# A change to a kernel

A Trainium2 kernel in Tile. Each change is traced through the code before it is run; then its result is given, and at the end why.

## The kernel

This version passes the check below. Parts that the changes do not touch are left out, as marked.

~~~python
from contextlib import ExitStack
import concourse.bass as bass
import concourse.tile as tile
from concourse import mybir
from concourse._compat import with_exitstack
from concourse.masks import make_identity
F32 = mybir.dt.float32
BF16 = mybir.dt.bfloat16
F16 = mybir.dt.float16
I32 = mybir.dt.int32
AF = mybir.ActivationFunctionType
OP = mybir.AluOpType
AX = mybir.AxisListType
P = 128
ALPHA = 0.2
EPS = 1e-5
TILES = 35
GT = 5
PITCH = 36
CHUNK = 15
RUN = 72
KC = 5
def bcast(ap, parts=P):
    return bass.AP(tensor=ap.tensor, offset=ap.offset, ap=[[0, parts], *[list(x) for x in ap.ap]])
@with_exitstack
def kernel_body(ctx: ExitStack, tc: tile.TileContext, x, src, dst, w_heads, b_heads, a_heads,
# ... lines 27 to 29 left out
    N, F = x.shape
    E = src.shape[0]
    H, D = b_heads.shape
    HD = H * D
    R1 = HD + H
    R2 = F + 1
    NE = w1.shape[0]
    KF = F // P
    KH = HD // P
    NB = -(-N // P)
    LAST = N - (NB - 1) * P
    EP = 125
    EC = E // EP
    assert EP * EC == E
    CAP = TILES * P
    PIT = PITCH * P
    SLOTS = NB * PIT + E + RUN
    W = CHUNK * KC
    SEGS = EC // W
    assert SEGS * W == EC and 2 * NB <= P and RUN <= (PITCH - TILES) * P
    CB = 7
    assert NB % CB == 0
    tiles = [TILES] * NB
    mean_tiles = (E - N) * LAST // N + LAST
    tiles[NB - 1] = min(TILES, -(-(mean_tiles + 256) // (P * GT)) * GT)
    RBL = 3
    NCH = -(-NB // RBL)
    ZROW = NB * P
    dram = ctx.enter_context(tc.tile_pool(name="dram", bufs=1, space=bass.MemoryType.DRAM))
    srt = dram.tile([2 * SLOTS, 1], F16, name="srt")
    srow = dram.tile([NB * PIT], BF16, name="srow")
    tab1 = dram.tile([NB * P + 1, R1], F32, name="tab1")
# ... lines 62 to 76 stand in the diff
    nc.gpsimd.iota(iota_e, pattern=[[1, NE]], base=0, channel_multiplier=0, allow_small_or_imprecise_dtypes=True)
    zero = const.tile([1, R1], F32, name="zero")
    nc.vector.memset(zero, 0.0)
    nc.sync.dma_start(tab1[ZROW:, :], zero)
    nc.sync.dma_start(tab2[ZROW:, :], zero[:, :R2])
    dst_idx = [const.tile([P, RBL * PITCH], I32, name=f"dst_idx{c}") for c in range(NCH)]
    sloc = [const.tile([P, RBL * PITCH], F32, name=f"sloc{c}") for c in range(NCH)]
    over_i = const.tile([1, 1], I32, name="over_i")
    s1 = const.tile([P, NB, H], F32, name="s1")
    s2 = const.tile([P, NB, 1], F32, name="s2")
    sel1 = const.tile([P, NB, 3, H], BF16, name="sel1")
    sel2 = const.tile([P, NB, 3, 1], BF16, name="sel2")
    def pieces(pool, to, of, k):
        left = pool.tile([P, NB, k], F32, name=f"left{k}")
        nc.vector.tensor_copy(to[:, :, 0, :], of)
        nc.vector.tensor_sub(left, of, to[:, :, 0, :])
        nc.vector.tensor_copy(to[:, :, 1, :], left)
# ... lines 94 to 99 stand in the diff
    nc.sync.dma_start(src_i, src.rearrange("(p c) -> p c", p=EP))
    dst_i = sp.tile([EP, EC], I32, name="dst_i")
    nc.scalar.dma_start(dst_i, dst.rearrange("(p c) -> p c", p=EP))
    none = sp.tile([P, NB * PITCH], F16, name="none")
    nc.gpsimd.memset(none, 0.0)
    for i in range(2):
        nc.sync.dma_start(srt[i * SLOTS:i * SLOTS + NB * PIT, :].rearrange("(p c) k -> p (c k)", p=P), none)
    block_no = sp.tile([EP, NB, W], F16, name="block_no")
    nc.gpsimd.iota(block_no, pattern=[[1, NB], [0, W]], base=0, channel_multiplier=0,
                   allow_small_or_imprecise_dtypes=True)
    place_no = sp.tile([EP, RUN, W], F16, name="place_no")
    nc.gpsimd.iota(place_no, pattern=[[1, RUN], [0, W]], base=0, channel_multiplier=0,
                   allow_small_or_imprecise_dtypes=True)
    before = sp.tile([P, P], F16, name="before")
    nc.vector.tensor_scalar(before, iota_n, iota_p, None, op0=OP.is_gt)
    eye = sp.tile([P, P], F16, name="eye")
    nc.vector.tensor_copy(eye, ident)
    ones = sp.tile([P, P], F32, name="ones")
    nc.vector.memset(ones, 1.0)
    tmp = sp.tile([EP, EC], I32, name="tmp")
    tmp2 = sp.tile([EP, EC], I32, name="tmp2")
    dig = sp.tile([EP, EC], F16, name="dig")
    nc.vector.tensor_single_scalar(tmp, src_i, 7, op=OP.logical_shift_right)
    nc.vector.tensor_copy(dig, tmp)
    kept = sp.tile([EP, 2, EC], F16, name="kept")
    nc.vector.tensor_scalar(tmp, src_i, P - 1, 3, op0=OP.bitwise_and, op1=OP.logical_shift_left)
    nc.vector.tensor_single_scalar(tmp2, dst_i, 10, op=OP.logical_shift_right)
    nc.vector.scalar_tensor_tensor(kept[:, 0, :], tmp, 8.0, tmp2, op0=OP.add, op1=OP.add)
    nc.vector.tensor_single_scalar(tmp, dst_i, 1023, op=OP.bitwise_and)
# ... lines 129 to 133 left out
    for d in range(1, CHUNK):
        same = sw.tile([EP, SEGS, CHUNK - 1, KC], F16, name="same")
        nc.vector.tensor_tensor(same[:, :, d - 1:, :], digs[:, :, d:, :], digs[:, :, :CHUNK - d, :], op=OP.is_equal)
# ... lines 137 to 139 left out
    nc.vector.tensor_single_scalar(start, iota_p, float(NB), op=OP.is_ge)
    nc.vector.tensor_scalar_mul(start, start, float(SLOTS - NB * PIT))
    nc.vector.scalar_tensor_tensor(start, iota_p, float(PIT), start, op0=OP.mult, op1=OP.add)
# ... lines 143 to 145 left out
    def batches(n, of):
        return [(i, min(i + of, n)) for i in range(0, n, of)]
    for g in range(SEGS):
        cols = slice(g * W, (g + 1) * W)
        here = sw.tile([EP, NB, W], F16, name="here", bufs=1)
        for lo, hi in batches(NB, 25):
            nc.vector.tensor_tensor(here[:, lo:hi], dig[:, None, cols].to_broadcast([EP, hi - lo, W]),
                                    block_no[:, lo:hi], op=OP.is_equal)
        up_ps = bank("ps", "up_ps")
# ... lines 155 to 161 left out
        pos = bank("pt", "pos")
        for lo, hi in batches(NB, 10):
            mine = sw.tile([EP, 10, W], F16, name="mine", bufs=3)
            nc.vector.tensor_mul(
                mine[:, :hi - lo].rearrange("p b (j k) -> p b j k", j=CHUNK),
                here[:, lo:hi].rearrange("p b (j k) -> p b j k", j=CHUNK),
                up[:EP, lo:hi, None, :].to_broadcast([EP, hi - lo, CHUNK, KC]))
            for b in range(lo, hi):
                nc.tensor.matmul(pos[:EP, :W], eye[:EP, :EP], mine[:, b - lo, :], start=(b == 0), stop=(b == NB - 1))
        place = sw.tile([EP, W], F16, name="place")
        nc.vector.tensor_add(place, pos[:EP, :W], left[:, cols])
        slot = sw.tile([EP, RUN, W], F16, name="slot")
        for r0, r1 in batches(RUN, 36):
            nc.vector.tensor_tensor(slot[:, r0:r1], place[:, None, :].to_broadcast([EP, r1 - r0, W]),
                                    place_no[:, r0:r1], op=OP.is_equal)
        what = sw.tile([EP, B2, W], F16, name="what")
        for i in range(2):
            for lo, hi in batches(NB, 25):
                nc.vector.tensor_mul(what[:, i * NB + lo:i * NB + hi], here[:, lo:hi],
                                     kept[:, i, None, cols].to_broadcast([EP, hi - lo, W]))
        c0 = g * KC
        nc.vector.tensor_tensor_scan(end[:B2, 1 + c0:1 + c0 + KC], count[:B2, c0:c0 + KC], count[:B2, c0:c0 + KC],
                                     initial=end[:B2, c0:c0 + 1], op0=OP.add, op1=OP.max)
        to = sw.tile([P, KC], I32, name="to")
        nc.vector.tensor_copy(to[:B2], end[:B2, c0:c0 + KC])
        for k in range(KC):
            run_ps = bank("acc", "run_ps")
# ... lines 189 to 191 left out
            run = sw.tile([P, RUN], F16, name="run", bufs=4)
            nc.scalar.copy(run[:B2], run_ps[:B2, :RUN])
            nc.gpsimd.indirect_dma_start(
                out=srt, out_offset=bass.IndirectOffsetOnAxis(ap=to[:B2, k:k + 1], axis=0),
                in_=run[:B2], in_offset=None)
    most = sp.tile([P, 2], F32, name="most")
    nc.vector.tensor_reduce(most[:NB, :1], count[:NB], axis=AX.X, op=OP.max)
# ... lines 199 to 201 left out
    nc.vector.tensor_single_scalar(room, iota_p, float(NB - 1), op=OP.is_ge)
    nc.vector.tensor_scalar(room, room, float((tiles[NB - 1] - TILES) * P), float(CAP), op0=OP.mult, op1=OP.add)
    nc.vector.tensor_tensor(most[:NB, 1:], most[:NB, 1:], room[:NB], op=OP.is_gt)
    over_ps = bank("pt", "over_ps")
    nc.tensor.matmul(over_ps[:, :2], ones[:NB, :], most[:NB, :], start=True, stop=True)
    over = sp.tile([P, 1], F32, name="over")
    nc.vector.tensor_reduce(over, over_ps[:, :2], axis=AX.X, op=OP.max)
# ... lines 209 to 211 left out
    nc.vector.tensor_scalar(good, over, -1.0, 1.0, op0=OP.mult, op1=OP.add)
    with ExitStack() as hs:
        hp = hs.enter_context(tc.tile_pool(name="h_c", bufs=1))
        hw = hs.enter_context(tc.tile_pool(name="h_w", bufs=2))
        C1 = HD + 2 * H
        wt = hp.tile([P, KF, C1], F32, name="wt")
        nc.scalar.dma_start(wt[:, :, :HD], w_heads.rearrange("(k p) n -> p k n", p=P))
        bias = hp.tile([P, C1], F32, name="bias")
        nc.scalar.dma_start(bias[:, :HD], bcast(b_heads.rearrange("h d -> (h d)")))
        pr = hp.tile([P, H, D], F32, name="pr")
        for i, part in enumerate((a_heads[:, D:], a_heads[:, :D])):
            av = hp.tile([P, H, D], F32, name=f"a_{i}")
            nc.scalar.dma_start(av, bcast(part))
            to = slice(HD + i * H, HD + (i + 1) * H)
            for of in [wt[:, k, :] for k in range(KF)] + [bias]:
                nc.vector.tensor_mul(pr, of[:, :HD].rearrange("p (h d) -> p h d", h=H), av)
                nc.vector.tensor_reduce(of[:, to], pr, axis=AX.X, op=OP.add)
# ... lines 229 to 231 left out
        nc.vector.tensor_copy(rest, bias[:1, :])
# ... lines 233 to 239 left out
        for c0 in range(0, NB, CB):
            xc = hw.tile([P, CB, F], F32, name="xc")
            full = min(CB, N // P - c0)
            if full < CB:
                nc.gpsimd.memset(xc[:, full, :], 0.0)
                nc.sync.dma_start(xc[:LAST, full, :], x[(NB - 1) * P:, :])
            nc.sync.dma_start(xc[:, :full, :], x[c0 * P:(c0 + full) * P, :].rearrange("(b p) f -> p b f", p=P))
            st = hw.tile([P, CB, nc.vector.BN_STATS_DIM], F32, name="st")
            mv = hw.tile([P, CB, 2], F32, name="mv")
            for i in range(CB):
                nc.vector.bn_stats(st[:, i, :], xc[:, i, :])
# ... lines 251 to 256 left out
            nc.vector.scalar_tensor_tensor(shift, mv[:, :, 0], -1.0, rstd, op0=OP.mult, op1=OP.mult)
            for i in range(CB):
                b = c0 + i
                xn = hw.tile([P, F], F32, name="xn")
                nc.scalar.activation(xn, xc[:, i, :], AF.Identity, scale=rstd[:, i:i + 1], bias=shift[:, i:i + 1])
                pt = bank("pt", "pt")
                for k in range(KF):
                    nc.tensor.transpose(pt[:, k * P:(k + 1) * P], xn[:, k * P:(k + 1) * P], ident)
                xt = hw.tile([P, KF, P], F32, name="xt")
                nc.scalar.copy(xt.rearrange("p k n -> p (k n)"), pt[:, :F])
                ph = bank("acc", "ph")
                pk = bank("ps", "pk")
                nc.tensor.matmul(ph, ones3, b3[:, :HD], start=True, stop=False)
                for k in range(KF):
                    nc.tensor.matmul(ph, xt[:, k, :], wt[:, k, :HD], start=False, stop=(k == KF - 1))
                nc.tensor.matmul(pk[:, :2 * H], ones3, b3[:, HD:], start=True, stop=False)
                for k in range(KF):
                    nc.tensor.matmul(pk[:, :2 * H], xt[:, k, :], wt[:, k, HD:], start=False, stop=(k == KF - 1))
                row = hw.tile([P, R1], F32, name="row")
                nc.scalar.copy(row[:, :HD], ph)
                nc.scalar.copy(row[:, HD:], pk[:, :H])
                nc.scalar.copy(s1[:, b, :], pk[:, H:2 * H])
                nc.sync.dma_start(tab1[b * P:(b + 1) * P, :], row)
        nc.sync.dma_start(ssrc1.rearrange("(b p) h -> p b h", p=P), s1)
        pieces(hp, sel1, s1, H)
    for c in range(NCH):
        n = min(RBL, NB - c * RBL) * PITCH
        t0 = c * RBL * PIT
        got = sw.tile([P, 2, P], F16, name="got")
        for i in range(2):
            nc.sync.dma_start(got[:n, i, :], srt[i * SLOTS + t0:i * SLOTS + t0 + n * P, :].rearrange(
                "(t p) k -> t (p k)", p=P))
        num = sw.tile([P, P], I32, name="num")
        nc.vector.tensor_scalar_mul(num[:n], got[:n, 0, :], good[:n])
        own = sw.tile([P, P], I32, name="own")
        nc.vector.tensor_single_scalar(own[:n], num[:n], 3, op=OP.logical_shift_right)
        lf = sw.tile([P, P], F32, name="lf")
        nc.vector.tensor_scalar_add(lf[:n], own[:n], -1.0)
        lb = sw.tile([P, P], BF16, name="lb")
        nc.vector.tensor_copy(lb[:n], lf[:n])
        nc.sync.dma_start(srow[t0:t0 + n * P].rearrange("(t p) -> t p", p=P), lb[:n])
        nc.vector.tensor_single_scalar(num[:n], num[:n], 7, op=OP.bitwise_and)
        df = sw.tile([P, P], F32, name="df")
        nc.vector.scalar_tensor_tensor(df[:n], num[:n], 1024.0, got[:n, 1, :], op0=OP.mult, op1=OP.add)
        void = sw.tile([P, P], F32, name="void")
        nc.vector.tensor_single_scalar(void[:n], lf[:n], 0.0, op=OP.is_lt)
        nc.vector.scalar_tensor_tensor(df[:n], void[:n], float(2 * ZROW), df[:n], op0=OP.mult, op1=OP.add)
        nc.vector.tensor_scalar_min(df[:n], df[:n], float(ZROW))
        pe = bank("pt", "pe")
        nc.tensor.transpose(pe[:, :n], df[:n, :], ident[:n, :n])
        nc.tensor.transpose(pe[:, P:P + n], lf[:n, :], ident[:n, :n])
        nc.vector.tensor_copy(dst_idx[c][:, :n], pe[:, :n])
# ... lines 309 to 386 stand in the diff
        gd = es.enter_context(tc.tile_pool(name=f"any_d{layer}", bufs=1, space=bass.MemoryType.DRAM))
        gc = es.enter_context(tc.tile_pool(name=f"any_c{layer}", bufs=1))
        gw = es.enter_context(tc.tile_pool(name=f"any_w{layer}", bufs=1))
        sums = gd.tile([rows + P, width], F32, name=f"sums{layer}")
        zeros = gc.tile([P, width], F32, name="zeros")
        nc.vector.memset(zeros, 0.0)
        for b in range(NB + 1):
            nc.sync.dma_start(sums[b * P:(b + 1) * P, :], zeros)
        lower = gc.tile([P, P], F32, name="lower")
        nc.vector.tensor_scalar(lower, iota_n, iota_p, None, op0=OP.is_lt)
        with tc.For_i(0, EC, 1) as i:
            si = gw.tile([EP, 1], I32, name="si")
            nc.sync.dma_start(si, src.rearrange("(p c) -> p c", p=EP)[:, bass.ds(i, 1)])
            di = gw.tile([EP, 1], I32, name="di")
            nc.sync.dma_start(di, dst.rearrange("(p c) -> p c", p=EP)[:, bass.ds(i, 1)])
            gt = gw.tile([EP, row], F32, name="gt_any")
            nc.gpsimd.indirect_dma_start(out=gt, out_offset=None, in_=table,
                                         in_offset=bass.IndirectOffsetOnAxis(ap=di, axis=0))
            sg = gw.tile([EP, k], F32, name="sg")
            nc.gpsimd.indirect_dma_start(out=sg, out_offset=None, in_=ssrc,
                                         in_offset=bass.IndirectOffsetOnAxis(ap=si, axis=0))
            nc.vector.tensor_add(sg, sg, gt[:, width:])
            ee = gw.tile([EP, k], F32, name="ee_any")
            edge_weights(gw, ee, sg)
            hv = gt[:, :width].rearrange("p (h d) -> p h d", h=k)
            nc.vector.tensor_mul(hv, hv, ee[:, :, None].to_broadcast([EP, k, width // k]))
            sf = gw.tile([EP, 1], F32, name="sf")
            nc.vector.tensor_copy(sf, si)
            wide = gw.tile([EP, P], F32, name="wide")
            nc.vector.tensor_copy(wide, sf.to_broadcast([EP, P]))
            pt = bank("pt", "pt_any")
            nc.tensor.transpose(pt[:, :EP], wide, ident[:EP, :EP])
            same = gw.tile([EP, EP], F32, name="same")
            nc.vector.tensor_scalar(same, pt[:EP, :EP], sf, None, op0=OP.is_equal)
# ... lines 421 to 423 left out
            nc.vector.tensor_reduce(many, prev, axis=AX.X, op=OP.max)
            to = gw.tile([EP, 1], F32, name="to")
            nc.vector.tensor_scalar(to, iota_p[:EP], float(rows), sf, op0=OP.add, op1=OP.subtract)
            nc.vector.scalar_tensor_tensor(to, to, many, sf, op0=OP.mult, op1=OP.add)
            ti = gw.tile([EP, 1], I32, name="ti")
            nc.vector.tensor_copy(ti, to)
            acc = bank("acc", "acc_any")
            nc.tensor.matmul(acc[:EP, :width], same, gt[:, :width], start=True, stop=True)
            old = gw.tile([EP, width], F32, name="old")
            nc.gpsimd.indirect_dma_start(out=old, out_offset=None, in_=sums,
                                         in_offset=bass.IndirectOffsetOnAxis(ap=ti, axis=0))
            nc.vector.tensor_add(old, old, acc[:EP, :width])
            nc.gpsimd.indirect_dma_start(out=sums, out_offset=bass.IndirectOffsetOnAxis(ap=ti, axis=0),
                                         in_=old, in_offset=None)
        return sums
    def middle(ms):
        mc = ms.enter_context(tc.tile_pool(name="mid_c", bufs=1))
        mw = ms.enter_context(tc.tile_pool(name="mid_w", bufs=2))
        C2 = F + 2
        gam = mc.tile([P, KH], F32, name="gam")
        bet = mc.tile([P, KH], F32, name="bet")
        with nc.allow_non_contiguous_dma(reason="a column of 128 features"):
            nc.scalar.dma_start(gam, g_heads.rearrange("h d -> (h d)").rearrange("(k p) -> p k", p=P))
            nc.scalar.dma_start(bet, beta_heads.rearrange("h d -> (h d)").rearrange("(k p) -> p k", p=P))
        wo = mc.tile([P, KH, C2], F32, name="wo")
        nc.scalar.dma_start(wo[:, :, :F], w_out.rearrange("(k p) n -> p k n", p=P))
        bo = mc.tile([P, C2], F32, name="bo")
        nc.scalar.dma_start(bo[:, :F], bcast(b_out))
        ao = mc.tile([P, 2, F], F32, name="ao")
        nc.scalar.dma_start(ao, bcast(a_out.rearrange("(s f) -> s f", s=2)))
        pr = mc.tile([P, F], F32, name="pr_m")
        for i in range(2):
            for of in [wo[:, k, :] for k in range(KH)] + [bo]:
                nc.vector.scalar_tensor_tensor(pr, of[:, :F], 1.0, ao[:, 1 - i, :], op0=OP.mult, op1=OP.mult,
# ... lines 458 to 464 stand in the diff
        def block_done(b, acc):
            av = acc.rearrange("p (h d) -> p h d", h=H)
            mean = mw.tile([P, H], F32, name="mean")
            nc.vector.tensor_reduce(mean, av, axis=AX.X, op=OP.add)
            nc.vector.tensor_scalar_mul(mean, mean, 1.0 / D)
            hc = mw.tile([P, H, D], F32, name="hc")
# ... lines 471 to 486 stand in the diff
                nc.scalar.activation(ht[:, k, :], pt[:, k * P:(k + 1) * P], AF.Relu, scale=gam[:, k:k + 1],
# ... lines 488 to 497 stand in the diff
            nc.vector.tensor_copy(s2[:, b, :], row[:, R2:])
        return block_done
    def tail(ts):
        BB = 4
        tp = ts.enter_context(tc.tile_pool(name="tok_c", bufs=1))
        tw = ts.enter_context(tc.tile_pool(name="tok_w", bufs=2))
        gam2 = tp.tile([P, F], F32, name="gam2")
        nc.scalar.dma_start(gam2, bcast(g_out))
        bet2 = tp.tile([P, F], F32, name="bet2")
        nc.scalar.dma_start(bet2, bcast(beta_out))
        rws = tp.tile([P, KF, NE], F32, name="rws")
        nc.scalar.dma_start(rws, router.rearrange("(k p) e -> p k e", p=P))
        w1s = tp.tile([P, NE, KF, F], F32, name="w1s")
        nc.scalar.dma_start(w1s, w1.rearrange("e (k p) n -> p e k n", p=P))
        b1s = tp.tile([P, NE, KF], F32, name="b1s")
        nc.scalar.dma_start(b1s, b1)
        b2s = tp.tile([NE, F], F32, name="b2s")
        nc.scalar.dma_start(b2s, b2)
        w2s = tp.tile([P, NE, KF, F], F32, name="w2s")
# ... lines 517 to 523 stand in the diff
                nc.vector.memset(xq[:, full, :], 0.0)
                nc.sync.dma_start(xq[:LAST, full, :], x[(NB - 1) * P:, :])
# ... lines 526 to 532 stand in the diff
            nc.vector.bn_aggr(m2, s6)
# ... lines 534 to 579 stand in the diff
                return tw.tile([P, BB, *dims], F32, name=name)[:, :nb]
            iota_b = iota_e[:, None, :].to_broadcast([P, nb, NE])
            red = scratch("red")
            nc.vector.tensor_reduce(red, logits, axis=AX.X, op=OP.max)
# ... lines 584 to 589 stand in the diff
            tops = []
            for i in range(2):
                top = scratch(f"top{i}")
                nc.vector.tensor_reduce(top, prob, axis=AX.X, op=OP.max)
                eq = scratch(f"eq{i}", NE)
                nc.vector.tensor_tensor(eq, prob, over_experts(top), op=OP.is_equal)
                nc.vector.scalar_tensor_tensor(eq, eq, -float(NE), iota_b, op0=OP.mult, op1=OP.add)
                lowest = scratch(f"lowest{i}")
                nc.vector.tensor_reduce(lowest, eq, axis=AX.X, op=OP.min)
                nc.vector.tensor_scalar_add(lowest, lowest, float(NE))
                one = scratch(f"one{i}", NE)
                nc.vector.tensor_tensor(one, iota_b, over_experts(lowest), op=OP.is_equal)
# ... lines 602 to 607 stand in the diff
            nc.vector.reciprocal(red, red)
# ... lines 609 to 674 stand in the diff
                nc.sync.dma_start(ssrc2.rearrange("(b p) h -> p b h", p=P), s2)
            sums = every_edge(es, 2, tab2, ssrc2, 1, F)
            done, more = tail(es)
            bw = es.enter_context(tc.tile_pool(name="back2", bufs=2))
# ... lines 679 to 685 stand in the diff
    import concourse.bacc as bacc
    from concourse.bass_utils import run_bass_kernel_spmd
    a = {k: np.asarray(v) for k, v in inputs.items()}
    H, D, F = a["L0_gnn_W_heads"].shape
    NE = a["L0_ffn_b1"].shape[0]
    laid = {
        "x": a["x"],
        "src": a["src"],
        "dst": a["dst"],
        "w_heads": a["L0_gnn_W_heads"].transpose(2, 0, 1).reshape(F, H * D),
        "b_heads": a["L0_gnn_b_heads"],
        "a_heads": a["L0_gnn_a_heads"],
        "g_heads": a["L0_gnn_g_heads"],
        "beta_heads": a["L0_gnn_beta_heads"],
        "w_out": a["L0_gnn_W_out"].T,
        "b_out": a["L0_gnn_b_out"],
        "a_out": a["L0_gnn_a_out"],
        "g_out": a["L0_gnn_g_out"],
        "beta_out": a["L0_gnn_beta_out"],
        "router": a["L0_ffn_router_w"].T,
        "w1": a["L0_ffn_w1"],
        "b1": a["L0_ffn_b1"].reshape(NE, F // P, P).transpose(2, 0, 1),
        "w2": a["L0_ffn_w2"],
        "b2": a["L0_ffn_b2"],
    }
    nc = bacc.Bacc("TRN2", target_bir_lowering=False, num_devices=1)
    arrays, args = {}, []
    for name, v in laid.items():
        v = np.ascontiguousarray(v)
        arrays[f"in_{name}_dram"] = v
        args.append(nc.dram_tensor(f"in_{name}_dram", v.shape, mybir.dt.from_np(v.dtype), kind="ExternalInput").ap())
    args.append(nc.dram_tensor("out_dram", a["x"].shape, F32, kind="ExternalOutput").ap())
# ... lines 718 to 721 left out
~~~

## The check

Each version is built for the chip and then run in the instruction-level simulator with its race detector on. The run must end, and the outputs must be finite and agree with the reference within bounds. A version can fail by a data race, a semaphore race, a deadlock, NaN or inf, wrong values, a read of memory that it has not written, or a refusal by the build. The simulator fills memory that was never written with NaN and refuses most reads of bytes that still belong to an earlier tile. Tile gives a tile its slot at its first write; tiles of one tag take their slots in the order in which the code first writes them, while other ready work may be reordered; a deadlock over slots is found when the kernel is built.

## Change 1, to the kernel above

~~~diff
--- before.py
+++ after.py
@@ -62,15 +62,17 @@
     ssrc1 = dram.tile([NB * P, H], F32, name="ssrc1")
     tab2 = dram.tile([NB * P + 1, R2], F32, name="tab2")
     const = ctx.enter_context(tc.tile_pool(name="const", bufs=1))
-    psum = ctx.enter_context(tc.tile_pool(name="psum", bufs=2, space=bass.MemoryType.PSUM))
+    banks = {}
+    def psum_of(stage, es, **bufs):
+        assert sum(bufs.values()) <= 8
+        banks["pool"] = es.enter_context(tc.tile_pool(name=f"psum_{stage}", bufs=1, space=bass.MemoryType.PSUM))
+        banks["bufs"] = bufs
     def bank(tag, name):
-        return psum.tile([P, 512], F32, tag=tag, name=name, bufs=1 if tag in ("ph", "iota") else 2)
+        return banks["pool"].tile([P, 512], F32, tag=tag, name=name, bufs=banks["bufs"][tag])
     ident = const.tile([P, P], F32, name="ident")
     make_identity(nc, ident)
     iota_n = const.tile([P, P], F32, name="iota_n")
     nc.gpsimd.iota(iota_n, pattern=[[1, P]], base=0, channel_multiplier=0, allow_small_or_imprecise_dtypes=True)
-    iota_ps = psum.tile([P, 512], F32, tag="iota", name="iota_ps", bufs=1)
-    nc.vector.tensor_copy(iota_ps[:, :P], iota_n)
     iota_p = const.tile([P, 1], F32, name="iota_p")
     nc.gpsimd.iota(iota_p, pattern=[[0, 1]], base=0, channel_multiplier=1, allow_small_or_imprecise_dtypes=True)
     iota_e = const.tile([P, NE], F32, name="iota_e")
@@ -94,6 +96,7 @@
         nc.vector.tensor_sub(left, left, to[:, :, 1, :])
         nc.vector.tensor_copy(to[:, :, 2, :], left)
     sort = ExitStack()
+    psum_of("sort", sort, acc=2, ps=2, pt=2, ph=1)
     sp = sort.enter_context(tc.tile_pool(name="sort", bufs=1))
     sw = sort.enter_context(tc.tile_pool(name="sort_w", bufs=2))
     src_i = sp.tile([EP, EC], I32, name="src_i")
@@ -309,78 +312,98 @@
         nc.vector.tensor_copy(sloc[c][:, :n], pe[:, P:P + n])
     sort.close()
     def edge_weights(pool, ee, sc):
-        lr = pool.tile(list(sc.shape), F32, name="lr")
+        lr = pool.tile(list(sc.shape), F32, name="lr", bufs=2)
         nc.vector.scalar_tensor_tensor(lr, sc, ALPHA, sc, op0=OP.mult, op1=OP.max)
         nc.scalar.activation(ee, lr, AF.Exp, scale=-1.0)
     def edges(es, layer, table, sel, k, width, block_done, more=None):
         row = width + k
-        eb = es.enter_context(tc.tile_pool(name=f"edge_b{layer}", bufs=6))
-        ew = es.enter_context(tc.tile_pool(name=f"edge_w{layer}", bufs=2))
-        state = {}
-        def first(b, g):
-            rb = eb.tile([P, GT * P], BF16, name="rb")
+        GB = 6 if k > 1 else 8
+        RB = 6
+        eb = es.enter_context(tc.tile_pool(name=f"edge_b{layer}", bufs=1))
+        if k > 1:
+            iota_ps = bank("iota", "iota_ps")
+            nc.vector.tensor_copy(iota_ps[:, :P], iota_n)
+        groups = [(b, g) for b in range(NB) for g in range(tiles[b] // GT)]
+        now = [{} for _ in groups]
+        accs = {}
+        def tile_of(n, name, shape, bufs, dtype=F32):
+            now[n][name] = eb.tile(shape, dtype, name=name, bufs=bufs)
+            return now[n][name]
+        def where(n):
+            b, g = groups[n]
+            return b, b // RBL, (b % RBL) * PITCH + g * GT
+        def sources(n):
+            b, g = groups[n]
             r0 = b * PIT + g * GT * P
-            nc.sync.dma_start(rb, bcast(srow[r0:r0 + GT * P]))
-            c, t0 = b // RBL, (b % RBL) * PITCH + g * GT
-            gt = ew.tile([P, GT, row], F32, name="gt", bufs=4)
+            nc.sync.dma_start(tile_of(n, "rb", [P, GT * P], RB, BF16), bcast(srow[r0:r0 + GT * P]))
+        def gather(n):
+            b, c, t0 = where(n)
+            gt = tile_of(n, "gt", [P, GT, row], GB)
             for j in range(GT):
                 nc.gpsimd.indirect_dma_start(
                     out=gt[:, j, :], out_offset=None, in_=table,
                     in_offset=bass.IndirectOffsetOnAxis(ap=dst_idx[c][:, t0 + j:t0 + j + 1], axis=0))
-            ot = ew.tile([P, GT * P], BF16, name="ot")
-            nc.vector.tensor_scalar(ot, rb, iota_p, None, op0=OP.is_equal)
-            ps = bank("ps", "ps")
+        def one_hot(n):
+            nc.vector.tensor_scalar(tile_of(n, "ot", [P, GT * P], 3, BF16), now[n]["rb"], iota_p, None, op0=OP.is_equal)
+        def source_sums(n):
+            ot = now[n]["ot"]
+            ps = now[n]["ps"] = bank("ps", "ps")
             for j in range(GT):
                 nc.tensor.matmul(ps[:, j * 3 * k:(j + 1) * 3 * k], ot[:, j * P:(j + 1) * P],
-                                 sel[:, b].rearrange("p t k -> p (t k)"), start=True, stop=True)
-            ssum = ps[:, 128:128 + GT * k].rearrange("p (j k) -> p j k", j=GT)
-            nc.vector.tensor_reduce(ssum, ps[:, :GT * 3 * k].rearrange("p (j t k) -> p j k t", j=GT, t=3), axis=AX.X,
-                                    op=OP.add)
-            sc = ew.tile([P, GT, k], F32, name="sc")
-            nc.vector.tensor_add(sc, ssum, gt[:, :, width:])
+                                 sel[:, groups[n][0]].rearrange("p t k -> p (t k)"), start=True, stop=True)
+        def weigh(n):
+            ssum = eb.tile([P, GT, k], F32, name="ssum", bufs=2)
+            nc.vector.tensor_reduce(ssum, now[n]["ps"][:, :GT * 3 * k].rearrange("p (j t k) -> p j k t", j=GT, t=3),
+                                    axis=AX.X, op=OP.add)
+            nc.vector.tensor_add(ssum, ssum, now[n]["gt"][:, :, width:])
             if k > 1:
-                ee = ps[:, 256:256 + GT * k].rearrange("p (j k) -> p j k", j=GT)
+                ee = now[n]["ee"] = bank("ee", "ee")[:, :GT * k].rearrange("p (j k) -> p j k", j=GT)
             else:
-                ee = ew.tile([P, GT, k], F32, name="ee")
-            edge_weights(ew, ee, sc)
-            hot = ew.tile([P, GT, P], F32, name="hot")
+                ee = tile_of(n, "ee", [P, GT, k], 3)
+            edge_weights(eb, ee, ssum)
+        def messages(n):
+            b, c, t0 = where(n)
+            gt, ee = now[n]["gt"], now[n]["ee"]
+            hot = tile_of(n, "hot", [P, GT, P], 3)
             sl = sloc[c][:, t0:t0 + GT]
             if k > 1:
                 nc.vector.tensor_tensor(hot, iota_ps[:, None, :P].to_broadcast([P, GT, P]),
                                         sl[:, :, None].to_broadcast([P, GT, P]), op=OP.is_equal)
-            else:
-                for j in range(GT):
-                    nc.vector.tensor_scalar(hot[:, j, :], iota_n, sl[:, j:j + 1], ee[:, j, :],
-                                            op0=OP.is_equal, op1=OP.mult)
-            return gt, ee, hot
-        def second(b, g, got):
-            gt, ee, hot = got
-            if g == 0:
-                state["acc"] = bank("acc", "acc")
-            acc = state["acc"]
-            if k > 1:
-                msg = ew.tile([P, GT, width], F32, name="msg")
+                msg = tile_of(n, "msg", [P, GT, width], 3)
                 nc.vector.tensor_mul(msg.rearrange("p j (h d) -> p j h d", h=k),
                                      gt[:, :, :width].rearrange("p j (h d) -> p j h d", h=k),
                                      ee[:, :, :, None].to_broadcast([P, GT, k, width // k]))
             else:
-                msg = gt
+                now[n]["msg"] = gt
+                for j in range(GT):
+                    nc.vector.tensor_scalar(hot[:, j, :], iota_n, sl[:, j:j + 1], ee[:, j, :],
+                                            op0=OP.is_equal, op1=OP.mult)
+        def add(n):
+            b, g = groups[n]
             last = tiles[b] // GT - 1
+            if g == 0:
+                accs[b] = bank("acc", "acc")
             for j in range(GT):
-                nc.tensor.matmul(acc[:, :width], hot[:, j, :], msg[:, j, :width], start=(g == 0 and j == 0),
-                                 stop=(g == last and j == GT - 1))
-            if g == last:
-                block_done(b, acc[:, :width])
-        pending = None
-        for b in range(NB):
-            for g in range(tiles[b] // GT):
-                got = first(b, g)
-                if pending is not None:
-                    second(*pending)
-                    if more:
-                        more()
-                pending = (b, g, got)
-        second(*pending)
+                nc.tensor.matmul(accs[b][:, :width], now[n]["hot"][:, j, :], now[n]["msg"][:, j, :width],
+                                 start=(g == 0 and j == 0), stop=(g == last and j == GT - 1))
+            now[n] = None
+            return b if g == last else None
+        stages = [(weigh, 2), (messages, 1), (source_sums, 4), (add, 0), (one_hot, 5), (sources, 5 + RB), (gather, GB)]
+        running = []
+        t = -5 - RB
+        with tc.manual_schedule():
+            while t < len(groups) or running or (more and more(len(groups))):
+                for stage, ahead in stages:
+                    if 0 <= t + ahead < len(groups):
+                        b = stage(t + ahead)
+                        if b is not None:
+                            running.append((t + 2, block_done(b, accs.pop(b)[:, :width])))
+                for of in list(running):
+                    if of[0] <= t and next(of[1], True):
+                        running.remove(of)
+                if more and t < len(groups):
+                    more()
+                t += 1
     def every_edge(es, layer, table, ssrc, k, width):
         row = width + k
         rows = NB * P
@@ -458,7 +481,7 @@
                                                accum_out=of[:, F + i:F + i + 1])
         ones_m = mc.tile([P, P], F32, name="ones_m")
         nc.vector.memset(ones_m, 1.0)
-        pw = bank("pt", "pw")
+        pw = bank("acc", "pw")
         for k in range(KH):
             nc.tensor.matmul(pw[:, :C2], ones_m, wo[:, k, :], start=(k == 0), stop=(k == KH - 1))
         nc.vector.tensor_sub(bo, bo, pw[:, :C2])
@@ -471,16 +494,20 @@
             nc.vector.tensor_sub(hc, av, mean[:, :, None].to_broadcast([P, H, D]))
             sq = mw.tile([P, H, D], F32, name="sq")
             nc.scalar.activation(sq, hc, AF.Square)
+            yield
             rs = mw.tile([P, H], F32, name="rs")
             nc.vector.tensor_reduce(rs, sq, axis=AX.X, op=OP.add)
             nc.vector.tensor_scalar(rs, rs, 1.0 / D, EPS, op0=OP.mult, op1=OP.add)
             nc.scalar.activation(rs, rs, AF.Sqrt)
+            yield
             nc.vector.reciprocal(rs, rs)
             nc.vector.tensor_mul(hc, hc, rs[:, :, None].to_broadcast([P, H, D]))
             hf = hc.rearrange("p h d -> p (h d)")
-            pt = bank("pt", "pt2")
+            pt = bank("mid", "pt2")
             for k in range(KH):
                 nc.tensor.transpose(pt[:, k * P:(k + 1) * P], hf[:, k * P:(k + 1) * P], ident)
+            yield
+            yield
             ht = mw.tile([P, KH, P], F32, name="ht")
             ex = mw.tile([P, KH, P], F32, name="ex")
             for k in range(KH):
@@ -488,10 +515,13 @@
                                      bias=bet[:, k:k + 1])
                 nc.scalar.activation(ex[:, k, :], pt[:, k * P:(k + 1) * P], AF.Exp, scale=gam[:, k:k + 1],
                                      bias=bet[:, k:k + 1])
+            yield
             nc.vector.scalar_tensor_tensor(ht, ex, 1.0, ht, op0=OP.min, op1=OP.add)
-            ph = bank("ph", "ph2")
+            ph = bank("mid", "ph2")
             for k in range(KH):
                 nc.tensor.matmul(ph[:, :C2], ht[:, k, :], wo[:, k, :], start=(k == 0), stop=(k == KH - 1))
+            yield
+            yield
             row = mw.tile([P, C2], F32, name="row2")
             nc.vector.tensor_add(row, ph[:, :C2], bo)
             nc.sync.dma_start(tab2[b * P:(b + 1) * P, :], row[:, :R2])
@@ -517,7 +547,7 @@
         for e in range(NE):
             nc.scalar.dma_start(w2s[:, e], w2[e].rearrange("(k p) n -> p k n", p=P))
         def load_x(c0):
-            xq = tw.tile([P, BB, F], F32, name="xq", bufs=3)
+            xq = tw.tile([P, BB, F], F32, name="xq", bufs=4)
             nb = min(BB, NB - c0)
             full = min(nb, N // P - c0)
             if full < nb:
@@ -526,7 +556,7 @@
             if full:
                 nc.sync.dma_start(xq[:, :full, :], x[c0 * P:(c0 + full) * P, :].rearrange("(b p) f -> p b f", p=P))
             return xq
-        def normed(to, of):
+        def scale_of(of):
             s6 = tw.tile([P, nc.vector.BN_STATS_DIM], F32, name="s6")
             m2 = tw.tile([P, 2], F32, name="m2")
             nc.vector.bn_stats(s6, of)
@@ -534,46 +564,62 @@
             r = tw.tile([P, 1], F32, name="r")
             nc.vector.tensor_scalar_add(r, m2[:, 1:], EPS)
             nc.scalar.activation(r, r, AF.Sqrt)
+            return m2, r
+        def normed(to, of, m2, r):
             nc.vector.reciprocal(r, r)
             nc.vector.tensor_scalar(to, of, m2[:, 0:1], r, op0=OP.subtract, op1=OP.mult)
-        state = {"next": load_x(0)}
+        state = {"next": load_x(0), "credit": 0.0}
         todo = []
         def block_done(b, acc):
             i = b % BB
             c0 = b - i
             nb = min(BB, NB - c0)
             if i == 0:
+                while len(todo) > 1:
+                    more(1)
                 state["x"] = state["next"]
                 if c0 + BB < NB:
                     state["next"] = load_x(c0 + BB)
-                state["tokt"] = tw.tile([P, KF, BB * P], F32, name="tokt")
-                state["logits"] = tw.tile([P, BB, NE], F32, name="logits")
+                state["tokt"] = tw.tile([P, KF, BB * P], F32, name="tokt", bufs=3)
+                state["logits"] = tw.tile([P, BB, NE], F32, name="logits", bufs=3)
             xq, tokt, logits = state["x"], state["tokt"], state["logits"]
+            xc = xq[:, i, :]
+            m2, r = scale_of(acc)
+            yield
             hb = tw.tile([P, F], F32, name="hb")
-            normed(hb, acc)
+            normed(hb, acc, m2, r)
             nc.vector.tensor_mul(hb, hb, gam2)
             nc.vector.tensor_add(hb, hb, bet2)
             ex = tw.tile([P, F], F32, name="ex2")
             nc.scalar.activation(ex, hb, AF.Exp)
+            yield
             nc.vector.tensor_scalar(ex, ex, 1.0, -1.0, op0=OP.min, op1=OP.add)
             nc.vector.scalar_tensor_tensor(ex, hb, 0.0, ex, op0=OP.max, op1=OP.add)
-            xc = xq[:, i, :]
             nc.vector.tensor_add(xc, xc, ex)
+            m2, r = scale_of(xc)
+            yield
             tok = tw.tile([P, F], F32, name="tok")
-            normed(tok, xc)
+            normed(tok, xc, m2, r)
             nc.vector.tensor_add(xc, xc, tok)
             pt = bank("pt", "pt3")
             for k in range(KF):
                 nc.tensor.transpose(pt[:, k * P:(k + 1) * P], tok[:, k * P:(k + 1) * P], ident)
+            yield
+            yield
             nc.scalar.copy(tokt[:, :, i * P:(i + 1) * P], pt[:, :F].rearrange("p (k n) -> p k n", k=KF))
+            yield
             pl = bank("pt", "pl")
             for k in range(KF):
                 nc.tensor.matmul(pl[:, :NE], tokt[:, k, i * P:(i + 1) * P], rws[:, k, :],
                                  start=(k == 0), stop=(k == KF - 1))
+            yield
+            yield
             nc.vector.tensor_copy(logits[:, i, :], pl[:, :NE])
             if i == nb - 1:
-                todo.append(experts(c0, nb, xq, tokt, routes(logits[:, :nb, :], nb)))
-        def routes(logits, nb):
+                comb = tw.tile([P, BB, NE], F32, name="comb", bufs=3)
+                yield from routes(logits[:, :nb, :], nb, comb[:, :nb])
+                todo.append(experts(c0, nb, xq, tokt, comb))
+        def routes(logits, nb, comb):
             def over_experts(v):
                 return v[:, :, None].to_broadcast([P, nb, NE])
             def scratch(name, *dims):
@@ -584,6 +630,7 @@
             nc.vector.tensor_sub(logits, logits, over_experts(red))
             prob = scratch("prob", NE)
             nc.scalar.activation(prob, logits, AF.Exp)
+            yield
             nc.vector.tensor_reduce(red, prob, axis=AX.X, op=OP.add)
             nc.vector.reciprocal(red, red)
             nc.vector.tensor_mul(prob, prob, over_experts(red))
@@ -602,6 +649,7 @@
                 if i == 0:
                     nc.vector.scalar_tensor_tensor(prob, one, -2.0, prob, op0=OP.mult, op1=OP.add)
                 tops.append((top, one))
+                yield
             (t0, o0), (t1, o1) = tops
             nc.vector.tensor_add(red, t0, t1)
             nc.vector.tensor_scalar_max(red, red, 1e-12)
@@ -609,66 +657,101 @@
             for t, o in tops:
                 nc.vector.tensor_mul(t, t, red)
                 nc.vector.tensor_mul(o, o, over_experts(t))
-            comb = tw.tile([P, BB, NE], F32, name="comb")
-            nc.vector.tensor_add(comb[:, :nb], o0, o1)
-            return comb
+            nc.vector.tensor_add(comb, o0, o1)
         def experts(c0, nb, xq, tokt, comb):
             W = nb * P
-            for i in range(nb):
-                pc = bank("ph", "pc")
-                nc.tensor.transpose(pc[:NE, :P], comb[:, i, :], ident)
-                ct = tw.tile([NE, P], F32, name="ct")
-                nc.vector.tensor_copy(ct, pc[:NE, :P])
-                pb2 = bank("iota", "pb2")
-                nc.tensor.matmul(pb2[:, :F], ct, b2s, start=True, stop=True)
-                nc.vector.tensor_add(xq[:, i, :], xq[:, i, :], pb2[:, :F])
-            yield True
-            for e in range(NE):
-                h1 = tw.tile([P, KF, BB * P], F32, name="h1")
-                for f in range(KF):
-                    ph = bank("pt", "ph3")
+            pairs = [(i, min(i + 2, nb)) for i in range(0, nb, 2)]
+            ct = tw.tile([NE, BB * P], F32, name="ct")
+            def combine():
+                pc = bank("ffn", "pc")
+                for i in range(nb):
+                    nc.tensor.transpose(pc[:NE, i * P:(i + 1) * P], comb[:, i, :], ident)
+                return lambda: nc.vector.tensor_copy(ct[:, :W], pc[:NE, :W])
+            def biases(lo, hi):
+                pb2 = bank("ffn", "pb2")
+                for i in range(lo, hi):
+                    nc.tensor.matmul(pb2[:, (i - lo) * F:(i - lo + 1) * F], ct[:, i * P:(i + 1) * P], b2s,
+                                     start=True, stop=True)
+                return lambda: nc.vector.tensor_add(
+                    xq[:, lo:hi, :], xq[:, lo:hi, :], pb2[:, :(hi - lo) * F].rearrange("p (i f) -> p i f", f=F))
+            def inner(e, f, h1):
+                ph = bank("ffn", "ph3")
+                for k in range(KF):
+                    nc.tensor.matmul(ph[:, :W], w1s[:, e, k, f * P:(f + 1) * P], tokt[:, k, :W],
+                                     start=(k == 0), stop=(k == KF - 1))
+                return lambda: nc.scalar.activation(h1[:, f, :W], ph[:, :W], AF.Gelu, bias=b1s[:, e, f:f + 1])
+            def outer(e, lo, hi, h1):
+                py = bank("ffn", "py")
+                for i in range(lo, hi):
                     for k in range(KF):
-                        nc.tensor.matmul(ph[:, :W], w1s[:, e, k, f * P:(f + 1) * P], tokt[:, k, :W],
-                                         start=(k == 0), stop=(k == KF - 1))
-                    nc.scalar.activation(h1[:, f, :W], ph[:, :W], AF.Gelu, bias=b1s[:, e, f:f + 1])
+                        nc.tensor.matmul(py[:, (i - lo) * F:(i - lo + 1) * F], h1[:, k, i * P:(i + 1) * P],
+                                         w2s[:, e, k, :], start=(k == 0), stop=(k == KF - 1))
+                def take():
+                    for i in range(lo, hi):
+                        nc.vector.scalar_tensor_tensor(xq[:, i, :], py[:, (i - lo) * F:(i - lo + 1) * F],
+                                                       comb[:, i, e:e + 1], xq[:, i, :], op0=OP.mult, op1=OP.add)
+                return take
+            def all_steps():
+                yield combine()
+                h1s = {}
+                for e in range(NE + 1):
+                    if e < NE:
+                        h1s[e] = tw.tile([P, KF, BB * P], F32, name="h1")
+                        for f in range(KF):
+                            yield inner(e, f, h1s[e])
+                    for lo, hi in pairs:
+                        if e == 0:
+                            yield biases(lo, hi)
+                        else:
+                            yield outer(e - 1, lo, hi, h1s[e - 1])
+            behind = []
+            for take in all_steps():
+                if len(behind) > 1:
+                    behind.pop(0)()
+                behind.append(take)
                 yield True
-                for i in range(nb):
-                    py = bank(("ph", "iota")[i % 2], "py")
-                    for k in range(KF):
-                        nc.tensor.matmul(py[:, :F], h1[:, k, i * P:(i + 1) * P], w2s[:, e, k, :],
-                                         start=(k == 0), stop=(k == KF - 1))
-                    nc.vector.scalar_tensor_tensor(xq[:, i, :], py[:, :F], comb[:, i, e:e + 1], xq[:, i, :],
-                                                   op0=OP.mult, op1=OP.add)
+            for take in behind:
+                take()
                 yield True
             if c0 + nb == NB:
                 nc.sync.dma_start(out[(NB - 1) * P:, :], xq[:LAST, nb - 1, :])
                 nb -= 1
             if nb:
                 nc.sync.dma_start(out[c0 * P:(c0 + nb) * P, :].rearrange("(b p) f -> p b f", p=P), xq[:, :nb, :])
-        def more(steps=1):
+        def more(steps=None):
+            if steps is None:
+                state["credit"] = min(state["credit"] + 1.5, 2.0)
+                steps = int(state["credit"])
+                state["credit"] -= steps
+            some = bool(todo)
             while todo and steps:
                 if next(todo[0], None):
                     steps -= 1
                 else:
                     todo.pop(0)
+            return some
         return block_done, more
     with ExitStack() as es:
+        psum_of("first", es, acc=2, ps=2, ee=2, mid=1, iota=1)
         edges(es, 1, tab1, sel1, H, HD, middle(es))
         pieces(es.enter_context(tc.tile_pool(name="sel2", bufs=1)), sel2, s2, 1)
     with ExitStack() as es:
+        psum_of("second", es, acc=2, ps=2, ffn=3, pt=1)
         done, more = tail(es)
         edges(es, 2, tab2, sel2, 1, F, done, more)
-        more(NE * 64)
     with tc.If(nc.values_load(over_i[:1, :1], min_val=0, max_val=1) > 0):
         with ExitStack() as es:
+            psum_of("first_any", es, acc=2, pt=2, mid=1)
             sums = every_edge(es, 1, tab1, ssrc1, H, HD)
             done = middle(es)
             bw = es.enter_context(tc.tile_pool(name="back", bufs=2))
             for b in range(NB):
                 got = bw.tile([P, HD], F32, name="got")
                 nc.sync.dma_start(got, sums[b * P:(b + 1) * P, :])
-                done(b, got)
+                for _ in done(b, got):
+                    pass
         with ExitStack() as es:
+            psum_of("second_any", es, acc=1, pt=2, ffn=3)
             gd = es.enter_context(tc.tile_pool(name="any_s", bufs=1, space=bass.MemoryType.DRAM))
             ssrc2 = gd.tile([NB * P, 1], F32, name="ssrc2")
             with nc.allow_non_contiguous_dma(reason="one element of a node"):
@@ -679,7 +762,8 @@
             for b in range(NB):
                 got = bw.tile([P, F], F32, name="got2")
                 nc.sync.dma_start(got, sums[b * P:(b + 1) * P, :])
-                done(b, got)
+                for _ in done(b, got):
+                    pass
                 more(NE * 64)
 def kernel(**inputs):
     import numpy as np
~~~

### Trace

1. The diff in order.
 - Setup: the one `psum` pool becomes `psum_of(stage, es, **bufs)`, and `iota_ps` leaves setup.
 - Sort: opens banks acc 2, ps 2, pt 2, ph 1.
 - `edges`: becomes seven stages under `tc.manual_schedule()`, with tags rb 6, gt `GB`, ot 3, ssum 2, hot 3, msg 3, and ee in its own bank or SBUF.
 - `middle`: `pw` moves to acc, `pt2` and `ph2` to `mid`, and `block_done` is a generator.
 - `tail`: `xq` 4 slots, `tokt`, `logits` and `comb` 3. `normed` is split, and `routes` yields.
 - `experts`: steps with delayed `take` closures on tag `ffn`.
 - Callers: psum stages of 8, 8, 5 and 6 banks; `done` is drained by a loop.

2. Sizes. N is not printed. `NB % CB == 0` and `2 * NB <= P` leave NB a multiple of 7, at most 63. E must be a multiple of 125*75 = 9375. N = 6250, E = 206250 = 22*9375 fits: NB = 49, LAST = 106, block mean 33*128 = 4224, and 4224+256 = 4480 = CAP. The guards `if full:` and `if nb:` in `tail` also matter only when the last group of four holds one block, and 49 = 12*4+1. So NB = 49 is inferred rather than printed. Full blocks have 7 groups, and the last has ceil((3498+256)/640) = 6.

3. Do the edge stages take slots that only later code releases? In program order `sources(n)` runs at t = n-11 and needs rb(n-6), last read by `one_hot(n-6)` at the same t, earlier in `stages`. `source_sums(n)` at t = n-4 needs ps(n-2), read by `weigh(n-2)` earlier in that trip. `gather(n)` at t = n-GB needs gt(n-GB), last read by `add` in the same trip for layer 2 and by `messages` one trip earlier for layer 1. The bank ee(n-2) is read at t = n-3, before n-2. All close. The first trip, t = -11, runs only `sources(0)`; `one_hot(0)` comes at -5, `weigh(0)` at -2. Near the end, `0 <= t + ahead < len(groups)` cuts each stage.

4. Does `mid` with one bank hold in `middle`? A block finishing at T starts at T+2. `pt2` is written at T+4 and read at T+6; `ph2` is written at T+7 and read at T+9. The next block's `pt2` comes at T+11, or T+10 for the 6-group last block. It closes. `acc(b)` is last read at T+2 in layer 1 and T+3 in layer 2, and acc(b+2) begins at T+8.

5. `tail` with pt 1: with S the first step, `pt3` is written at S+3 and read at S+5, `pl` at S+6 and S+8, and the next `pt3` comes at S+10 (S+9 for the last block). Closed.

6. Is `xq` at 4 slots enough? At `i == 0` of group c, `while len(todo) > 1: more(1)` leaves at most c-2 pending, while c-1 is appended later (S+11 against S+7). Live are c-2, c-1, c and c+1: four. `tokt` and `comb` at 3 fit as well.

7. Operands. `messages` reads `iota_ps` in PSUM with `sl` in SBUF, and `gt` in SBUF with `ee` in PSUM. The Trainium skill's PSUM page allows VectorE at most one PSUM tensor input, which holds. `weigh` sends its sum to SBUF. In `py` two column ranges share a bank, but the first group finishes before the second group's `start=True`; by the same page that clears bits and no data, so the first sums stay.

8. `experts`: how far behind are the takes? The loop issues step s, then `if len(behind) > 1: behind.pop(0)()` calls the take of s-2, then appends. While step s issues its matmuls, takes up to s-3 exist. Three `ffn` banks are held, matching `ffn=3`.

9. Full group, nb = 4, pairs (0,2) and (2,4). `(hi - lo) * F` in a 512-column bank bounds F at 256; take KF = 2. Steps: 0 combine, 1-2 inner(0), 3-4 biases, 5-6 inner(1), 7-8 outer(0). Biases at 3 need take 0: called in step 2. Outer(0) at 7 needs takes 1 and 2: called. At `e == NE` there is no inner: inner(NE-1) is s-4 and s-3, outer(NE-2) is s-2 and s-1, and outer(NE-1) is s. It needs take s-3, the last one called. It closes with no margin.

10. Last group, c0 = 48, nb = 1: `pairs = [(0, 1)]`. Does the margin survive? At trip e = NE-1 the steps are inner(NE-1,0) at s-3, inner(NE-1,1) at s-2, outer(NE-2) at s-1. Trip NE goes directly to `yield outer(e - 1, lo, hi, h1s[e - 1])` at s. While it issues, `behind` is [take s-2, take s-1]. Take s-2 is `nc.scalar.activation(h1[:, 1, :W], ...)`, the only writer of the f = 1 half of this `h1`. The matmul with k = 1 reads `h1[:, 1, 0:128]` first in program order, and the Gelu is traced only after it.

11. Could Tile's ordering rescue it? Its dependencies come from accesses in traced order, so this pair is a read followed by a write: the Gelu is made to wait for the matmul. `h1` has 2 slots; this tile took its slot at the f = 0 write, and the f = 1 bytes are still those of an earlier `h1` in that slot, from expert NE-3 or the preceding group. That is a read of another tile's bytes.

12. Does another KF escape? With KF = 1, biases are step 2 and read `ct` before take 0 is called, an unwritten read already in the first group. With KF = 2 step 10 holds.

13. Remaining places. The drain: `more(len(groups))` returns whether work existed, so the loop ends after one empty call. In the fallback, `mid`, `pt` and `ffn` cover the printed `bank` calls; lines 421 to 423 are left out. `tail` is traced there too with the same order, though guarded by the `If`.

14. Weighing: slot order, banks and operands close. The certain fault, on every schedule given NB = 49, is the last group's outer product for the last expert reading half of `h1` before its Gelu. Wrong values would follow only if stale bytes were allowed, and the simulator refuses them. The forecast is a refused read of bytes this tile has not written. What stays uncertain is the inferred NB; an NB of 35, 56 or 63 would keep two pairs.

Verdict before the run: it reads memory that it has not written, or goes out of bounds (chance of passing: 8 in 100).

### Result

The version read memory that it had not written, or went out of bounds.

~~~text
RuntimeError: Attempt to read data for sbuf tensor h1_42527 (id: 6632) accessed memory that's potentially conflicting with
  - h1_42501 (line 699, id: 6630)
~~~

## Trying a fix

Step 10 found it: `h1_42527` is the two-slot `h1`, and `h1_42501` (line 699, its `tw.tile` call) is the earlier tile whose bytes remain. With one pair, `if len(behind) > 1:` keeps the f = 1 Gelu waiting. The lag must shrink to one step there.

~~~diff
--- before.py
+++ after.py
@@ -707,5 +707,5 @@
             behind = []
             for take in all_steps():
-                if len(behind) > 1:
+                if len(behind) >= len(pairs):
                     behind.pop(0)()
                 behind.append(take)
~~~

With two pairs the test is the old one. With one pair, take s-2 is called before step s issues, so both Gelu writes of the last `h1` precede `outer`. At most two `ffn` banks are then held, below three, and no tile is added. Takes keep their order. The remaining risk is a fault in the final store or the fallback, which the stopped run may have hidden; little of the printed path is left. Chance of passing: 90 in 100.

The patched version passed the check.

The pass confirms that one step of lag in a one-pair group puts both Gelu writes of the last `h1` ahead of `outer`; the patched version was not run on a chip. The patch cures the fault. It gives up one step of the delay between matmuls and their `take` in such a group, and two-pair groups keep theirs. The pass does not prove NB = 49.

## Why change 1 failed

The deciding rule is the code's trace order: a tile's writer has to be traced before its reader, because a read traced first gives only a read followed by a write. The checker's refusal to read an earlier tile's bytes exposes it. Before the change, each Gelu was traced directly after its own matmuls and before the `py` loop. A chip would be harmed too: the matmul would use old activations (not run).

The trace in hindsight. The forecast was right. Step 10 decided it, resting on step 8's count of takes up to s-3; step 11 gave the two-slot reuse that the message shows as two `h1` tiles. Step 2's NB = 49 is an inference from unprinted shapes; the result fits it but does not prove it, since 42 or 21 would also leave one pair. Step 13's list of tags leaves out `acc`, which `acc_any` and `pw` take and which both fallback stages open. The patched version keeps the printed stages, so its pass agrees with the closings of steps 3 to 7; about the chip that pass settles nothing.

To carry over. When a software pipeline delays the closures that write a tile, count, for every group size and also in the trips that leave steps out, how many steps lie between the step that returns the closure and the first step that reads the tile, and whether the delayed call runs before or after the generator advances.
